# A change to a kernel

A Trainium2 kernel in raw Bass. Each change is traced through the code before it is run; then its result is given, and at the end why.

## The inputs

The reference program's inputs, by name, type and shape:

~~~text
L0_attn_x: float32 [2, 1024, 128]
L0_attn_w_dw: float32 [128, 3]
L0_attn_w_pw: float32 [128, 128]
L0_attn_w_qkv: float32 [384, 128]
L0_attn_w_o: float32 [128, 128]
L0_attn_w_gate: float32 [128, 128]
L0_attn_b_gate: float32 [128]
L0_attn_ln_g: float32 [128]
L0_attn_ln_b: float32 [128]
L0_attn_w_moe_gate: float32 [4, 128]
L0_attn_w1: float32 [4, 512, 128]
L0_attn_b1: float32 [4, 512]
L0_attn_w2: float32 [4, 128, 512]
L0_attn_b2: float32 [4, 128]
L0_ffn_wg: float32 [128, 8]
L0_ffn_w_gate: float32 [8, 128, 512]
L0_ffn_w_down: float32 [8, 512, 128]
L0_c: float32 [2, 128]
L0_wmod: float32 [128, 768]
~~~

## The kernel

This version passes the check below. Parts that the changes do not touch are left out, as marked.

~~~python
from contextlib import ExitStack
import concourse.bass as bass
from concourse import mybir
F32 = mybir.dt.float32
F32R = mybir.dt.float32r
BF16 = mybir.dt.bfloat16
U32 = mybir.dt.uint32
ALU = mybir.AluOpType
ACT = mybir.ActivationFunctionType
AX = mybir.AxisListType
P = 128
BATCH, SEQ, D = 2, 1024, 128
TOKENS = BATCH * SEQ
TILES = TOKENS // P
BT = 4
NBLK = TILES // BT
W = BT * P
TPB = SEQ // P
# ... lines 19 to 21 left out
HEADS = 16
DH = D // HEADS
M1 = DH + 1
CH = M1 * D
NH9 = M1 * HEADS
E1 = 4
# ... lines 28 to 41 left out
def block_kernel(nc, x, small, proj, wmod, w1, w2, b2, w_up, w_down, const, cmask, out):
    with ExitStack() as ctx:
        def sb(name, shape, dt=F32):
            return ctx.enter_context(nc.sbuf_tensor(name, shape, dt))
        def sem(name):
            return ctx.enter_context(nc.semaphore(name))
# ... lines 48 to 60 left out
        w2_sb = sb("w2_sb", [P, E1, FC, D])
# ... lines 62 to 66 left out
        x_sb = sb("x_sb", [P, TILES, D])
        x2 = sb("x2", [P, TILES, D])
        h3r = sb("h3r", [P, TILES, ROW])
# ... lines 70 to 79 left out
        vx = sb("vx", [P, 2, BT, NH9])
        rot_b = sb("rot_b", [P, BT, 2 * D])
        phi = sb("phi", [P, 2, BT, 2 * D])
        kv = sb("kv", [P, 2, DH * D])
# ... lines 84 to 87 left out
        rden = sb("rden", [P, 2, HEADS])
# ... lines 89 to 100 left out
        mv = [sb(f"mv{i}", [P, TILES, 2]) for i in range(3)]
        ve = [sb(f"ve{i}", [P, TILES]) for i in range(3)]
        rstd = [sb(f"rstd{i}", [P, TILES]) for i in range(3)]
        shift = [sb(f"shift{i}", [P, TILES]) for i in range(2)]
# ... lines 105 to 120 left out
        ohb = sb("ohb", [P, TILES, 2 * E2], BF16)
        before = sb("before", [P, NG, 2 * E2], BF16)
        chose = sb("chose", [P, 2 * E2])
        exps = sb("exps", [P, TILES, 2])
        loc = sb("loc", [P, 3, BT])
        dest = sb("dest", [P, TILES, 2])
        past = sb("past", [P, 2, BT])
        dest_i = sb("dest_i", [P, TILES, 2], U32)
        count = sb("count", [P, E2])
        addr = sb("addr", [P, 4, BT])
        back_i = sb("back_i", [P, E2, BT], U32)
        back = wide[:, 0:TILES * 2 * D].rearrange("p (k t d) -> p k t d", t=TILES, k=2)
        second, trash, in_first, row_w = (
            acc[:, 0, i * E2 * BT:(i + 1) * E2 * BT].rearrange("p (e t) -> p e t", e=E2) for i in range(4))
        def gate_rows(e):
            return (conv if e % 2 == 0 else diff)[:].rearrange("p (t d) -> p t d", t=BT)
        def rows(e):
            return phi[:, e % 2].rearrange("p t d -> p (t d)")[:, 0:BT * ROW].rearrange("p (t d) -> p t d", t=BT)
        L = lambda n: [sem(f"{n}_{i}") for i in range(NBLK)]
        x_in = L("x_in")
        small_in, mod_in, proj_in, w2_in, wd_in = (sem(n) for n in ("small_in", "mod_in", "proj_in", "w2_in", "wd_in"))
        wst_in = [sem(f"wst_in_{i}") for i in range(3)]
        w_high, w_split = sem("w_high"), sem("w_split")
        zero_ready, zeroed = sem("zero_ready"), sem("zeroed")
        sc_ready, scb_ready, mod_ps, mod_ready = (sem(n) for n in ("sc_ready", "scb_ready", "mod_ps", "mod_ready"))
        pads_ready, v_ones = sem("pads_ready"), sem("v_ones")
        modb_ready, rot0_ready, exp0_ready, phi0_ready = (
            sem(n) for n in ("modb_ready", "rot0_ready", "exp0_ready", "phi0_ready"))
        dve_step, pool_step = sem("dve_step"), sem("pool_step")
        var_ready = [sem(f"var{i}_ready") for i in range(3)]
        rstd_ready = [sem(f"rstd{i}_ready") for i in range(3)]
        xh_ready, hT_ps, hT_ready, taps_ready, conv0_ready, conv_ready, pw_ps, x1_ready, diff_ready = (
            sem(n) for n in ("xh_ready", "hT_ps", "hT_ready", "taps_ready", "conv0_ready", "conv_ready", "pw_ps", "x1_ready",
# ... lines 154 to 161 stand in the diff
                             "h2T_ready", "h2_split"))
        mix_ps, mix_shift, mix_exp, mix_ready, gwT_ps, gwT_ready, b2_ps, acc_ready, x3_ready, h2_high = (
            sem(n) for n in ("mix_ps", "mix_shift", "mix_exp", "mix_ready", "gwT_ps", "gwT_ready", "b2_ps",
                             "acc_ready", "x3_ready", "h2_high"))
        up_ps, hid_ready, down_ps, down_added, last_ps, last_added = (
            sem(n) for n in ("up_ps", "hid_ready", "down_ps", "down_added", "last_ps", "last_added"))
        h3_ready, h3T_ps, h3T_ready, route_ps, route_shift, route_exp, onehot_ready, before_ready, pos_ps, dest_ready = (
            sem(n) for n in ("h3_ready", "h3T_ps", "h3T_ready", "route_ps", "route_shift", "route_exp",
                             "onehot_ready", "before_ready", "pos_ps", "dest_ready"))
        firsts_in = sem("firsts_in")
        seconds_in = [sem(f"seconds_in_{q}") for q in range(NG)]
        rows_in = [sem(f"rows_in_{e}") for e in range(E2)]
        rowsT_ps, rowsT_hi, rowsT_lo, eup_ps, ehid_ready, edown_ps, eout_ready, back_i_ready = (
            sem(n) for n in ("rowsT_ps", "rowsT_hi", "rowsT_lo", "eup_ps", "ehid_ready", "edown_ps", "eout_ready",
                             "back_i_ready"))
# ... lines 177 to 182 stand in the diff
        HALF_BANKS = ((7, 2), (3, 4))
        LAST_BANKS = (6, 7, 0, 1)
        def live(blk):
            return 0 <= blk < NBLK
        def qkv_bank(t):
            blk, j = divmod(t, BT)
            return ((B_Q, B_KV, B_KV + 1, B_M), (B_Q, B_UP[0], B_UP[1], B_Q))[min(blk, 1)][j] if blk < 3 else B_Q
        def pw_bank(blk):
            return B_DN if 1 <= blk <= 2 else B_D
        def route_bank(q):
            return B_D if q < LAST - 1 else B_Q
        def mix_bank(e):
            return B_DN
        def cols(ap, blk, pad):
            o = pad + (blk % BPB) * W
            return ap[:, blk // BPB, o:o + W]
        def wait_phi(engine, t):
            if t == 0:
# ... lines 201 to 206 stand in the diff
            return ap[:, blk * BT:(blk + 1) * BT]
        def group(ap, g):
            t, n = GROUPS[g]
            return ap[:, t:t + n]
        def hidden(e, c):
            if e < NBLK * E1 - 2:
                return hid[:, e % 2, c, :]
            if e == NBLK * E1 - 2:
                return kv[:].rearrange("p i n -> p (i n)")[:, c * W:(c + 1) * W]
            half = (rot_b, qk)[c // 2]
            return half[:].rearrange("p t d -> p (t d)")[:, c % 2 * W:(c % 2 + 1) * W]
        def xstage(e):
            return (xh if e % 2 == 0 else xm)[:]
        def gelus(act, e):
            for c in range(FC):
                u = e * FC + c
                act.wait_ge(eup_ps, u + 1)
                if e >= 2 and c == 0:
                    act.wait_ge(edown_ps, 2 * (e - 1))
                if e < 2 and c == 0:
                    act.wait_ge(last_ps, 4)
                nc.scalar.activation(hid[:, e % 2, c, :], ps[:, 2 + c, :], ACT.Gelu).then_inc(ehid_ready, 1)
        def load_back(engine, k):
            for half in chosen_written:
                engine.wait_ge(half, 16 * BT * E2 // 2)
            cv = chosen[0:2 * TOKENS, :].rearrange("(k b p t) d -> p k b (t d)", k=2, b=NBLK, p=P)
            for b in range(NBLK):
                engine.dma_start(tiles(back[:, k], b).rearrange("p t d -> p (t d)"), cv[:, k, b]) \
# ... lines 235 to 237 left out
        def _(sp):
# ... lines 239 to 250 left out
            sp.dma_start(w2_sb[:], w2).then_inc(w2_in, 16)
            sp.dma_start(b2_sb[:], b2).then_inc(w2_in, 16)
# ... lines 253 to 263 left out
            sp.wait_ge(firsts_in, 16 * TILES)
# ... lines 265 to 278 left out
        def _(pool):
# ... lines 280 to 289 left out
            for par in range(2):
                for j in range(BT):
                    last = g.memset(vx[:, par, j, DH * HEADS:NH9], 1.0)
# ... lines 293 to 300 left out
            def inv_std(i, blk):
                pool.wait_ge(var_ready[i], blk + 1)
                a = step(g.tensor_scalar(tiles(ve[i], blk), tiles(mv[i], blk)[:, :, 1], LN_EPS, None, ALU.add))
                a = step(g.tensor_scalar(tiles(shift[i], blk), tiles(mv[i], blk)[:, :, 0], -1.0, None, ALU.mult))
                pool.wait_ge(pool_step, a)
                ins = g.tensor_tensor(tiles(rstd[i], blk), tiles(ve[i], blk), mhalf[:], ALU.pow)
                pool.wait_ge(pool_step, step(ins))
                g.tensor_tensor(tiles(shift[i], blk), tiles(shift[i], blk), tiles(rstd[i], blk), ALU.mult) \
                    .then_inc(rstd_ready[i], 1)
            def split(k):
                hi, lo = (w[:, k % E1, :] for w in up_weights(k))
                pool.wait_ge(w_high, k + 1)
                g.tensor_tensor(lo, wst[:, k % E1, :], hi.bitcast(F32), ALU.subtract).then_inc(w_split, 1)
            def difference(blk):
                pool.wait_ge(x1_ready, blk + 1)
                if blk >= 1:
                    pool.wait_ge(og_ps, blk)
                g.tensor_tensor(diff[:], cols(x1T, blk, 1), cols(x1T, blk, 0), ALU.subtract) \
                    .then_inc(diff_ready, 1)
            def residual3(blk):
                pool.wait_ge(down_added, (blk + 1) * E1)
                ga = modb[:, blk // BPB, 0, None, :].broadcast_to([P, BT, D])
                pool.wait_ge(pool_step, step(g.tensor_tensor(acc[:], acc[:], ga, ALU.mult)))
                g.tensor_tensor(tiles(x_sb, blk), acc[:], tiles(x_sb, blk), ALU.add).then_inc(x3_ready, 1)
            def rotate_sum(blk):
# ... lines 326 to 331 stand in the diff
                                     in_=h3r[:, t, :], in_offset=None).then_inc(done, 16)
            def scatters(q, which=(1, 0), j0=0, j1=BT):
                t0, n = GROUPS[q]
                pool.wait_ge(dest_ready, q + 1)
                for k in which:
                    if k == 0 and q >= 1 and j0 == 0:
                        pool.wait_ge(seconds_in[q - 1], 16 * GROUPS[q - 1][1])
                    for t in range(t0 + j0, t0 + min(n, j1)):
                        scatter(k, t, firsts_in if k == 0 else seconds_in[q])
            inv_std(0, 0)
            inv_std(0, 1)
            for s in range(STEPS):
                b, f = divmod(s, BT)
                if f == 3 and b >= 2 and live(b + 1):
                    rotate_sum(b + 1)
                if f == 2 and live(b - 1):
                    inv_std(1, b - 1)
                if f == 2 and b < 2:
                    rotate_sum(b + 1)
                if f == 0 and live(b - 3):
                    residual3(b - 3)
                if f == 1 and live(b - 3):
                    inv_std3(b - 3)
                if f == 1 and b - 4 == 1:
                    scatters(1, (1,))
                if f == 2 and live(b + 2):
# ... lines 358 to 365 stand in the diff
                    scatters(1, (0,))
            scatters(LAST - 1, (1,), 0, 3)
            inv_std3(LAST)
            scatters(LAST - 1, (1,), 3, 4)
            scatters(LAST - 1, (0,), 0, 2)
            inv_std3(LAST + 1)
            scatters(LAST - 1, (0,), 2, 4)
            scatters(LAST)
            scatters(LAST + 1)
            for e in range(E1):
                split(2 * E1 + e)
            for e in range(E2):
                for j in range(BT):
                    pool.wait_ge(eout_ready, BT * e + j + 1)
                    g.indirect_dma_start(out=chosen, out_offset=bass.IndirectOffsetOnAxis(back_i[:, e, j:j + 1], 0),
                                         in_=xstage(e)[:, j, :], in_offset=None).then_inc(chosen_written[e % 2], 16)
        @block.scalar
        def _(act):
            a_ = nc.scalar
            act.wait_ge(small_in, 48)
            a_.activation(scT[:], s_sb[:, S_C:S_C + 2], ACT.Silu).then_inc(sc_ready, 1)
            def normalise(i, blk, src, dst, done):
                act.wait_ge(rstd_ready[i], blk + 1)
                for j in range(BT):
# ... lines 390 to 398 left out
            def high_part(k):
                act.wait_ge(wst_in[k // E1], 16)
                if k == E1:
                    act.wait_ge(zeroed, 16 * (E2 + BT))
                if k == 2 * E1:
                    act.wait_ge(up_ps, NBLK * E1 * FC)
                a_.activation(up_weights(k)[0][:, k % E1, :], wst[:, k % E1, :], ACT.Copy).then_inc(w_high, 1)
# ... lines 406 to 411 left out
                    act.wait_ge(h2T_ps, blk)
                normalise(1, blk, x2, xm, xm_ready)
            def hT_evac(blk):
                b = blk // BPB
                act.wait_ge(hT_ps, blk + 1)
                if blk == 0:
                    act.wait_ge(mod_ready, 1)
                    act.wait_ge(pads_ready, 1)
                a_.activation(cols(hT, blk, 2), ps[:, B_D, :], ACT.Identity, bias=modT[:, 0, b:b + 1],
                              scale=modT[:, 1, b:b + 1]).then_inc(hT_ready, 1)
                if blk == LAST:
                    act.wait_ge(hT_ready, blk + 1)
                    a_.activation(conv[:], cols(hT, blk, 0), ACT.Copy, scale=s_sb[:, S_DW:S_DW + 1]) \
                        .then_inc(conv0_ready, 1)
            def x1_evac(blk):
                act.wait_ge(pw_ps, blk + 1)
                ins = a_.activation(cols(x1T, blk, 1), ps[:, pw_bank(blk), :], ACT.Copy)
                if blk % BPB == 0:
                    ins = a_.activation(x1T[:, blk // BPB, 0:1], ps[:, pw_bank(blk), 0:1], ACT.Copy)
                ins.then_inc(x1_ready, 1)
            def qkv_evac(t):
                blk, j = t // BT, t % BT
                act.wait_ge(qkv_ps, t + 1)
# ... lines 435 to 441 stand in the diff
                              ps[:, qkv_bank(t), 2 * D:3 * D].rearrange("p (h m) -> p m h", m=DH), ACT.Copy) \
                    .then_inc(qkv_ready, 1)
            def phi_exp(blk):
                act.wait_ge(rot_ready, blk + 1)
                if blk >= 1:
                    act.wait_ge(phi_ready, blk)
                a_.activation(rot_b[:], phi[:, blk % 2], ACT.Exp)
                a_.activation(qk[:], phi[:, blk % 2], ACT.Relu).then_inc(exp_ready, 1)
            def qT_evac(t):
                act.wait_ge(qT_ps, t + 1)
                if t >= 2:
                    act.wait_ge(tail_ps, t - 1)
                a_.activation(qT[:, t % 2, :], ps[:, B_Q, 384:512], ACT.Copy).then_inc(qT_ready, 1)
            def attT_evac(t):
                blk, j = t // BT, t % BT
                act.wait_ge(attT_ps, t + 1)
                if j == 0 and blk >= 1:
                    act.wait_ge(x2_ps, blk)
                a_.activation(attT[:, j * P:(j + 1) * P], ps[:, B_Q, 384:512], ACT.Copy).then_inc(attT_ready, 1)
            def gate_evac(blk):
                act.wait_ge(og_ps, blk + 1)
                if blk >= 1:
                    act.wait_ge(x2T_ready, blk)
# ... lines 465 to 489 left out
            def silu(u):
# ... lines 491 to 494 left out
                if e == NBLK * E1 - 2:
                    act.wait_ge(tail_ps, TILES)
# ... lines 497 to 520 left out
            a_.activation(rot_b[:, 0], phi[:, 0, 0], ACT.Exp)
            a_.activation(qk[:, 0], phi[:, 0, 0], ACT.Relu).then_inc(exp0_ready, 1)
# ... lines 523 to 525 left out
            a_.activation(rot_b[:, 1:], phi[:, 0, 1:], ACT.Exp)
            a_.activation(qk[:, 1:], phi[:, 0, 1:], ACT.Relu).then_inc(exp_ready, 1)
            for s in range(STEPS):
                b, f = divmod(s, BT)
# ... lines 530 to 534 left out
                def query(s):
                    if s < TILES:
                        qT_evac(s)
                def attended(s):
                    if 1 <= s <= TILES:
# ... lines 540 to 568 left out
                    if b >= 2 and live(b - 1):
                        xhat2(b - 1)
                    silus(0)
                    if live(b - 3):
                        h3T_evac(b - 3)
                    query(s)
                    if b == 1:
                        xhat2(0)
                    if live(b - 1):
                        h2T_evac(b - 1)
                    silus(2)
                    attended(s)
                if f == 3:
                    query(s)
                    if b + 2 == LAST:
                        xhat(LAST)
                    silus(0)
                    if live(b - 3):
                        route_exps(b - 3)
                    if live(b + 1):
                        phi_exp(b + 1)
                    if live(b - 1):
                        mix_exps(b - 1)
                    silus(2)
# ... lines 593 to 600 stand in the diff
            for q in range(LAST, NG):
                h3T_evac(q)
                route_exps(q)
            for e in range(E2):
                act.wait_ge(rowsT_ps, e + 1)
                if e >= 2:
                    act.wait_ge(eup_ps, FC * (e - 1))
                a_.activation(h2h[:, e % 2, :], ps[:, e % 2, :], ACT.Copy).then_inc(rowsT_hi, 1)
                if e >= 1:
                    gelus(act, e - 1)
            gelus(act, E2 - 1)
            load_back(a_, 1)
        @block.vector
        def _(dve):
            v = nc.vector
            n = [0]
            def step(ins):
                n[0] += 1
                ins.then_inc(dve_step, 1)
                return n[0]
            def after(k=None):
                dve.wait_ge(dve_step, n[0] if k is None else k)
            v.memset(hT[:, :, 0:2], 0.0).then_inc(pads_ready, 1)
            statistics = []
# ... lines 625 to 634 left out
            def modulation():
                dve.wait_ge(sc_ready, 1)
                v.tensor_copy(scb[:], scT[:, :, None].broadcast_to([P, 2, P])).then_inc(scb_ready, 1)
                v.tensor_scalar(hbg[:], s_sb[:, S_BG:S_BG + 1], 0.5, None, ALU.mult)
# ... lines 639 to 641 left out
            def residual_scales():
                dve.wait_ge(modb_ready, 1)
                v.tensor_scalar(modb[:, :, 2, :], modb[:, :, 2, :], 1.0, None, ALU.add)
                for m in (0, 3):
                    s = modb[:, :, m, :]
                    t0, t1 = gtmp[:, 0], gtmp[:, 1]
                    step(v.tensor_scalar(t0, s, -1.0, None, ALU.mult))
# ... lines 649 to 652 left out
                    step(v.tensor_scalar(t0, s, 0.0, 2.0, ALU.is_ge, ALU.mult))
# ... lines 654 to 656 left out
                    step(v.tensor_tensor(s, t0, t1, ALU.mult))
                    after()
            def ln1(blk):
                dve.wait_ge(x_in[blk], 16)
                stats(0, blk, tiles(x_sb, blk))
            def tap_weights():
                dve.wait_ge(proj_in, 16)
                for k in range(2):
                    v.tensor_scalar(taps[:, k, :], proj_sb[:, 0:P], s_sb[:, S_DW + k:S_DW + k + 1], None, ALU.mult)
                v.scalar_tensor_tensor(taps[:, 2, :], proj_sb[:, 0:P], s_sb[:, S_DW + 2:S_DW + 3], ident,
                                       ALU.mult, ALU.add).then_inc(taps_ready, 1)
            def conv_taps(blk):
                dve.wait_ge(conv0_ready, 1)
                h = hT[:, blk // BPB, (blk % BPB) * W:(blk % BPB) * W + W + 2]
                step(v.scalar_tensor_tensor(conv[:], h[:, 1:1 + W], s_sb[:, S_DW + 1:S_DW + 2], conv[:],
                                            ALU.mult, ALU.add))
                after()
                v.scalar_tensor_tensor(conv[:], h[:, 2:2 + W], s_sb[:, S_DW + 2:S_DW + 3], conv[:],
                                       ALU.mult, ALU.add).then_inc(conv_ready, 1)
            def residual1(blk):
                dve.wait_ge(pw_ps, blk + 1)
                v.tensor_tensor(cols(x1T, blk, 1), ps[:, pw_bank(blk), :], cols(hT, blk, 2), ALU.add) \
                    .then_inc(x1_ready, 1)
            def rotate(blk):
                dve.wait_ge(qkv_ready, BT * blk + BT)
# ... lines 682 to 688 stand in the diff
                i = (blk % BPB * BT + j0) * DH
                cs, sn = (c_sb[:, c + i:c + i + nj * DH].rearrange("p (t e) -> p t e", t=nj)[:, :, None, :]
                          .broadcast_to([P, nj, 2 * HEADS, DH]) for c in (C_COS, C_SIN))
                q4 = qk[:, j0:j1].rearrange("p t (h e) -> p t h e", e=DH)
                v.tensor_tensor(phi[:, blk % 2, j0:j1].rearrange("p t (h e) -> p t h e", e=DH), q4, cs, ALU.mult)
                pair = lambda ap: ap.rearrange("p t h (f two) -> p t h f two", two=2)
                return v.tensor_tensor(pair(rot_b[:, j0:j1].rearrange("p t (h e) -> p t h e", e=DH)),
                                       pair(q4)[:, :, :, :, ::-1], pair(sn), ALU.mult)
            def first_features():
                dve.wait_ge(qkv_ready, 1)
                step(rotated(0, 0, 1))
                after()
                v.tensor_tensor(phi[:, 0, 0], phi[:, 0, 0], rot_b[:, 0], ALU.add).then_inc(rot0_ready, 1)
                dve.wait_ge(exp0_ready, 1)
                v.scalar_tensor_tensor(phi[:, 0, 0], rot_b[:, 0], 1.0, qk[:, 0], ALU.min, ALU.add) \
                    .then_inc(phi0_ready, 1)
                outer(0)
                dve.wait_ge(qkv_ready, BT)
                step(rotated(0, 1, BT))
                after()
                v.tensor_tensor(phi[:, 0, 1:], phi[:, 0, 1:], rot_b[:, 1:], ALU.add).then_inc(rot_ready, 1)
                dve.wait_ge(exp_ready, 1)
                v.scalar_tensor_tensor(phi[:, 0, 1:], rot_b[:, 1:], 1.0, qk[:, 1:], ALU.min, ALU.add) \
                    .then_inc(phi_ready, 1)
            def feature(blk):
                dve.wait_ge(exp_ready, blk + 1)
                v.scalar_tensor_tensor(phi[:, blk % 2], rot_b[:], 1.0, qk[:], ALU.min, ALU.add).then_inc(phi_ready, 1)
            def outer(t):
                blk, j = t // BT, t % BT
                wait_phi(dve, t)
                if t == 0:
                    dve.wait_ge(v_ones, 1)
                    dve.wait_ge(qkv_ready, 1)
                else:
# ... lines 723 to 733 stand in the diff
                q_ = phi[:, t // BT % 2, j, 0:D]
                dve.wait_ge(cum_ps, t + 1)
                if t >= 1:
                    dve.wait_ge(att_ready, t)
                v.tensor_tensor(qp[:, 0:DH * D].rearrange("p (m c) -> p m c", m=DH),
                                ps[:, B_KV:B_KV + 2, :].rearrange("p b (m c) -> p (b m) c", m=4),
                                q_[:, None, :].broadcast_to([P, DH, D]), ALU.mult).then_inc(cum_read, 1)
                dve.wait_ge(tail_ps, t + 1)
                a = step(v.tensor_tensor(qp[:, DH * D:CH], ps[:, B_M, 0:D], q_, ALU.mult))
                if not lastt:
                    v.tensor_tensor(state[:], ps[:, B_M, 2 * D + 16:2 * D + 16 + NH9], headmask, ALU.mult) \
                        .then_inc(state_ready, 1) if t <= TPB else state_add(t)
                else:
                    v.tensor_copy(state[0:1, 0:1], state[0:1, 0:1]).then_inc(state_ready, 1)
                dve.wait_ge(cum_read, t + 1)
                after(a)
                a = step(v.tensor_reduce(nd[:, 0, :], qp[:].rearrange("p (c d) -> p c d", d=DH), AX.X, ALU.add))
                if t == BT + 2:
                    split2(0)
                after(a)
                if first:
                    r, ins = 0, v.tensor_scalar(rden[:, 0, :], nd[:, 0, D:NH9], DEN_EPS, None, ALU.add)
                else:
# ... lines 757 to 759 left out
                ins.then_inc(tail_read, 1)
                dve.wait_ge(tail_read, t + 1)
                a = step(v.reciprocal(rden[:, 1, :], rden[:, 0, :]))
                after(a)
                if t >= 2:
                    dve.wait_ge(attT_ps, t - 1)
                v.tensor_tensor(att[:, t % 2, :].rearrange("p (h m) -> p m h", m=DH),
                                nd[:, r, 0:D].rearrange("p (m h) -> p m h", m=DH),
                                rden[:, 1, None, :].broadcast_to([P, DH, HEADS]), ALU.mult).then_inc(att_ready, 1)
            def state_add(t):
                a = step(v.tensor_tensor(gtmp[:, 0, 0:2].rearrange("p a d -> p (a d)")[:, 0:NH9],
                                         ps[:, B_M, 2 * D + 16:2 * D + 16 + NH9], headmask, ALU.mult))
                after(a)
                v.tensor_tensor(state[:], gtmp[:, 0, 0:2].rearrange("p a d -> p (a d)")[:, 0:NH9], state[:],
                                ALU.add).then_inc(state_ready, 1)
            def residual2(blk):
# ... lines 776 to 778 left out
                step(v.scalar_tensor_tensor(x2T[:], gate[:], 1.0, ps[:, B_D, :], ALU.add, ALU.mult))
                after()
                v.scalar_tensor_tensor(x2T[:], x2T[:], 0.5, cols(x1T, blk, 1), ALU.mult, ALU.add) \
# ... lines 782 to 791 left out
            def mix_a(blk):
# ... lines 793 to 796 left out
                v.tensor_tensor(sm[:], lp, sm_r[:, 0, :, None].broadcast_to([P, BT, E1]), ALU.subtract) \
                    .then_inc(mix_shift, 1)
            def mix_b(blk):
# ... lines 800 to 806 left out
                v.tensor_tensor(gwp[:, blk % 2, 0:BT * E1].rearrange("p (t e) -> p t e", t=BT), sm[:],
                                sm_r[:, 1, :, None].broadcast_to([P, BT, E1]), ALU.mult).then_inc(mix_ready, 1)
# ... lines 809 to 815 left out
            def add_expert(e):
                dve.wait_ge(down_ps, e + 1)
                for j in range(BT):
                    c = j * E1 + e % E1
                    last = v.scalar_tensor_tensor(acc[:, j, :], ps[:, mix_bank(e), j * D:(j + 1) * D],
                                                  gwp[:, e // E1 % 2, c:c + 1], acc[:, j, :], ALU.mult, ALU.add)
                last.then_inc(down_added, 1)
                dve.wait_ge(down_added, e + 1)
            def add_last(h, i):
                dve.wait_ge(last_ps, 2 * h + i + 1)
                for e in range(NBLK * E1 - E1 + 2 * i, NBLK * E1 - E1 + 2 * i + 2):
                    for j in (2 * h, 2 * h + 1):
                        n = (e % 2 * 2 + j % 2) * D
                        c = j * E1 + e % E1
                        last = v.scalar_tensor_tensor(acc[:, j, :], ps[:, HALF_BANKS[h][i], n:n + D],
                                                      gwp[:, LAST % 2, c:c + 1], acc[:, j, :], ALU.mult, ALU.add)
# ... lines 832 to 835 left out
            def residual3(q):
                t, n = GROUPS[q]
                a_, ga = acc[:, t % BT:t % BT + n], modb[:, t // TPB, 0, None, :].broadcast_to([P, n, D])
                step(v.tensor_tensor(a_, a_, ga, ALU.mult))
# ... lines 840 to 852 left out
            def norm3(q):
                t0, n = GROUPS[q]
                b = t0 // TPB
                dve.wait_ge(rstd_ready[2], q + 1)
                for t in range(t0, t0 + n):
                    step(v.scalar_tensor_tensor(h3[:, t, :], x_sb[:, t, :], mv[2][:, t, 0:1], modb[:, b, 2, :],
                                                ALU.subtract, ALU.mult))
                after()
                for t in range(t0, t0 + n):
                    last = v.scalar_tensor_tensor(h3[:, t, :], h3[:, t, :], rstd[2][:, t:t + 1], modb[:, b, 1, :],
                                                  ALU.mult, ALU.add)
                last.then_inc(h3_ready, 1)
            def bc(ap):
                return ap[:, :, None].broadcast_to([P, ap.shape[1], E2])
            def route_a(q):
# ... lines 868 to 883 left out
                expert = c_sb[:, None, None, C_EXP:C_EXP + E2].broadcast_to([P, n, 2, E2])
                a = step(v.tensor_tensor(o.rearrange("p t (k e) -> p t k e", k=2), expert,
                                         ex[:, :, 0:n].rearrange("p k t -> p t k")[:, :, :, None].broadcast_to([P, n, 2, E2]),
# ... lines 887 to 894 left out
            def route_b(q):
                n = GROUPS[q][1]
                tail = group(h3r, q)
                v.tensor_copy(tail[:, :, D], group(c_sb[:, C_TOK:C_TOK + TILES], q))
                for k, base in ((0, 0), (1, CAP - 1)):
                    v.tensor_scalar(group(exps, q)[:, :, k], ex[:, k, 0:n], float(CAP), float(base), ALU.mult, ALU.add)
                dve.wait_ge(route_exp, q + 1)
                step(v.tensor_scalar(tail[:, :, D + 1], tail[:, :, D + 2], -0.5, 0.5, ALU.mult, ALU.add))
                after()
            def route_c(q):
# ... lines 905 to 908 left out
                firsts = ps[:, B_D, None, BT * 2 * E2:BT * 2 * E2 + E2].broadcast_to([P, n, E2])
                step(v.tensor_tensor(rt[:, 0:2, 0:n], pp, o, ALU.mult))
                step(v.tensor_tensor(rt[:, 2, 0:n], firsts, o[:, 1], ALU.mult))
# ... lines 912 to 918 left out
                v.tensor_scalar(past[:, 0, 0:n], loc[:, 0, 0:n], float(CAP), float(SLOTS), ALU.is_ge, ALU.mult)
# ... lines 920 to 922 left out
                step(v.tensor_scalar(past[:, 1, 0:n], past[:, 1, 0:n], float(CAP), float(SLOTS), ALU.is_ge, ALU.mult))
# ... lines 924 to 927 left out
            def slot_kinds():
                slot = c_sb[:, None, C_SLOT:C_SLOT + BT].broadcast_to([P, E2, BT])
                step(v.tensor_tensor(second, slot, count[:, :, None].broadcast_to([P, E2, BT]), ALU.is_ge))
                after()
                step(v.scalar_tensor_tensor(trash, second, -float(TOKENS),
                                            c_sb[:, C_TRASH:].rearrange("p (e t) -> p e t", e=E2), ALU.mult, ALU.add))
                after()
            def row_addresses(e):
                dve.wait_ge(rows_in[e], 16)
                number, w_first, w_diff = (rows(e)[:, :, D + i] for i in range(3))
                step(v.scalar_tensor_tensor(addr[:, 0, :], second[:, e, :], float(TOKENS), number, ALU.mult, ALU.add))
                v.tensor_scalar(in_first[:, e, :], number, float(SEQ), None, ALU.is_le)
                step(v.scalar_tensor_tensor(addr[:, 1, :], number, 0.0, trash[:, e, :], ALU.is_equal, ALU.mult))
                step(v.tensor_tensor(addr[:, 2, :], second[:, e, :], w_diff, ALU.mult))
# ... lines 942 to 944 left out
                after()
                v.tensor_copy(back_i[:, e, :], addr[:, 3, :]).then_inc(back_i_ready, 1)
                dve.wait_ge(back_i_ready, e + 1)
            ln1(0)
            dve.wait_ge(small_in, 48)
            modulation()
            tap_weights()
            ln1(1)
            first_features()
            for s in range(STEPS):
                b, f = divmod(s, BT)
                if f == 1 and live(b - 2):
                    acc_start(b - 2)
                if 0 <= s - LAG - 2 < LAST * E1 and f != 0:
                    add_expert(s - LAG - 2)
                if f == 2 and b == NBLK + 1:
                    add_last(0, 0)
                if f == 1 and b + 1 == LAST:
                    residual1(b + 1)
                if f == 2 and b < 2:
                    rotate(b + 1)
                if f == 3:
                    if live(b - 1):
# ... lines 968 to 974 stand in the diff
                if s < TILES:
                    attend(s)
                if f == 0:
                    if live(b - 1):
                        residual2(b - 1)
                    if live(b - 3):
                        dve.wait_ge(x3_ready, b - 2)
                        stats3(b - 3)
                    if live(b - 4):
                        route_c(b - 4)
                if f == 1:
                    if live(b - 1):
                        ln2(b - 1)
                    if live(b + 2):
                        ln1(b + 2)
                    if live(b - 3):
                        norm3(b - 3)
                    if b == 2:
                        residual_scales()
                if f == 2:
                    if b >= 2 and live(b - 1):
                        split2(b - 1)
                    if live(b - 3):
# ... lines 998 to 1036 left out
            def row_gates(e):
                if e >= 2:
                    dve.wait_ge(eout_ready, BT * (e - 1))
                for j in range(BT):
                    last = v.scalar_tensor_tensor(gate_rows(e)[:, j, :], gtmp[:, 0, 0, :], in_first[:, e, j:j + 1],
                                                  modb[:, 1, 3, :], ALU.mult, ALU.add)
# ... lines 1043 to 1047 left out
            for e in range(E2):
# ... lines 1049 to 1054 left out
                for j in range(BT):
# ... lines 1056 to 1061 left out
                    v.scalar_tensor_tensor(xstage(e)[:, j, :], ps[:, bank, j * D:(j + 1) * D], row_w[:, e, j:j + 1],
                                           gate_rows(e)[:, j, :], ALU.mult, ALU.mult).then_inc(eout_ready, 1)
# ... lines 1064 to 1073 left out
        def _(pe):
# ... lines 1075 to 1101 left out
            def pointwise(blk):
                if blk < LAST:
                    pe.wait_ge(hT_ready, blk + 1)
                    if blk == 0:
                        pe.wait_ge(taps_ready, 1)
                    claim(pw_bank(blk), x1_ready, blk + 1)
                    for k in range(3):
                        last = mm(ps[:, pw_bank(blk), :], taps[:, k, :], cols(hT, blk, k), start=(k == 0), stop=(k == 2))
                    last.then_inc(pw_ps, 1)
                    return
                pe.wait_ge(conv_ready, 1)
                claim(pw_bank(blk), x1_ready, blk + 1)
                mm(ps[:, pw_bank(blk), :], proj_sb[:, 0:P], conv[:]).then_inc(pw_ps, 1)
            def qkv(t):
                blk = t // BT
                pe.wait_ge(x1_ready, blk + 1)
                bank = qkv_bank(t)
                claim(bank, qkv_ready, t + 1)
                o = 1 + (t % TPB) * P
                mm(ps[:, bank, 0:3 * D], x1T[:, blk // BPB, o:o + P], proj_sb[:, P:4 * P]).then_inc(qkv_ps, 1)
            def q_transpose(t):
                wait_phi(pe, t)
                claim(B_Q, qT_ready, t + 1)
                m.transpose(ps[:, B_Q, 384:512], phi[:, t // BT % 2, t % BT, 0:D], ident).then_inc(qT_ps, 1)
# ... lines 1126 to 1132 stand in the diff
                mm(ps[:, B_KV + 1, :], tri, kv_[:, 512:1024]).then_inc(cum_ps, 1)
                claim(B_M, tail_read, t + 1)
                if t % TPB != TPB - 1:
                    sums = 0 < t < TPB
                    mm(ps[:, B_M, 2 * D + 16:2 * D + 16 + NH9], phi[:, blk % 2, j, D:2 * D], vx[:, blk % 2, j, :],
                       stop=not sums)
                if t % TPB != 0:
                    pe.wait_ge(qT_ready, t + 1)
                    pe.wait_ge(state_ready, t)
                    if t < TPB - 1:
                        mm(ps[:, B_M, 2 * D + 16:2 * D + 16 + NH9], ident, state[:], start=False)
                    mm(ps[:, B_M, D:D + NH9], qT[:, t % 2, :], state[:])
                mm(ps[:, B_M, 0:D], tri, phi[:, blk % 2, j, D:2 * D]).then_inc(tail_ps, 1)
            def att_transpose(t):
                pe.wait_ge(att_ready, t + 1)
                claim(B_Q, attT_ready, t + 1)
                m.transpose(ps[:, B_Q, 384:512], att[:, t % 2, :], ident).then_inc(attT_ps, 1)
            def out_and_gate(blk):
                pe.wait_ge(attT_ready, BT * (blk + 1))
                pe.wait_ge(diff_ready, blk + 1)
                claim(B_D, x2T_ready, blk + 1)
                mm(ps[:, B_D, :], proj_sb[:, 4 * P:5 * P], attT[:])
                claim(B_Q, gate_ready, blk + 1)
                mm(ps[:, B_Q, :], proj_sb[:, 5 * P:6 * P], diff[:]).then_inc(og_ps, 1)
# ... lines 1157 to 1172 left out
            def mix_bias(blk):
                pe.wait_ge(gwT_ready, blk + 1)
                if blk == 0:
                    pe.wait_ge(w2_in, 32)
# ... lines 1177 to 1248 left out
                    mm(o, ones, ohb[:, t, :], start=(t == t0), stop=False)
                mm(o, ones, before[:, q, :], start=False).then_inc(pos_ps, 1)
            def warm(products, bank=B_M):
                if bank in freed:
                    pe.wait_ge(*freed[bank])
                for _ in range(products):
                    mm(ps[:, bank, 0:2 * P], ones, cm_sb[:].rearrange("p m n -> p (m n)"))
            pe.wait_ge(small_in, 48)
            modulation()
            warm(7)
            transposes(B_D, xh, xh_ready, 1, hT_ps, hT_ready)
            modulation_rows()
            pointwise(0)
            for j in range(BT):
                qkv(j)
            for s in range(STEPS):
                b, f = divmod(s, BT)
                e = s - LAG
                def ups(c0):
                    if 0 <= e < NBLK * E1:
                        for c in range(c0, c0 + 2):
                            up(e * FC + c)
                def downs(ahead=0):
# ... lines 1272 to 1277 stand in the diff
                        last_downs(0, k)
                def attention(order):
                    for part in order:
                        if part == "q" and s < TILES:
                            q_transpose(s)
                            if s in (0, 3, 4):
                                warm((8, 0, 0, 14, 10)[s], B_DN)
                        if part == "a" and 1 <= s <= TILES:
                            att_transpose(s - 1)
                        if part == "p" and s < TILES:
                            prefix(s)
                if f == 0:
                    if live(b + 1):
                        transposes(B_D, xh, xh_ready, b + 2, hT_ps, hT_ready)
                    ups(0)
                    attention("q")
                    if live(b - 2):
                        mix_weights_transpose(b - 2)
                    downs()
                    attention("pa")
                    if b == 0:
                        warm(8, B_DN)
                    if live(b - 1):
# ... lines 1301 to 1409 left out
def kernel(**inputs):
# ... lines 1411 to 1433 left out
    const[:, C_BD:C_BD + NH9] = (i // DH)[:, None] == np.arange(NH9) % HEADS
    inv = (f(1) / f(10000) ** (np.arange(0, DH, 2, dtype=f) / f(DH))).astype(f)
    theta = (np.arange(SEQ, dtype=f)[:, None] * inv).astype(f)
    cos = np.repeat(np.cos(theta), 2, axis=1).reshape(TPB, P, DH).transpose(1, 0, 2)
    sin = (np.repeat(np.sin(theta), 2, axis=1) * np.tile([-1, 1], DH // 2)).reshape(TPB, P, DH).transpose(1, 0, 2)
    const[:, C_COS:C_COS + TPB * DH] = cos.reshape(P, -1)
    const[:, C_SIN:C_SIN + TPB * DH] = sin.reshape(P, -1)
    const[:, C_EXP:C_EXP + E2] = np.arange(E2)
    t = np.arange(TILES)
    const[:, C_TOK:C_TOK + TILES] = t // BT * W + i[:, None] * BT + t % BT + 1
# ... lines 1444 to 1456 left out
~~~

## The check

Each version is built for the chip and then run in the instruction-level simulator with its race detector on. The run must end, and the outputs must be finite and agree with the reference within bounds. A version can fail by a data race, a semaphore race, a deadlock, NaN or inf, wrong values, a read of memory that it has not written, or a refusal by the build. The simulator fills memory that was never written with NaN and refuses most reads of bytes that still belong to an earlier tile. The race detector takes semaphore waits and drains, with what follows from them, as order. Queue order serves between TensorE's matmuls and transposes, except in the row-tile case below; on another engine it does not order a compute instruction's write after an earlier compute instruction's read, whatever the distance. It also counts as data races, when nothing orders them, two engines on one PSUM bank and 32-partition quadrant, reads included; two matmuls from different row tiles of one tiling mode into one bank and quadrant; and two Pool instructions in which different Q7 cores both read or both write the same 16 partitions, the cores being counted from each operand's start partition. A wait on an engine's compute instruction covers its earlier compute instructions. Most reads of SBUF or PSUM bytes last written under another tensor's name are refused, padding included.

## Change 1, to the kernel above

~~~diff
--- before.py
+++ after.py
@@ -154,8 +154,8 @@
                              "diff_ready"))
         qkv_ps, qkv_ready, rot_parts, rot_ready, exp_ready, phi_ready = (
             sem(n) for n in ("qkv_ps", "qkv_ready", "rot_parts", "rot_ready", "exp_ready", "phi_ready"))
-        kv_ready, cum_ps, tail_ps, qT_ps, qT_ready, cum_read, tail_read, state_ready, att_ready, attT_ps, attT_ready = (
-            sem(n) for n in ("kv_ready", "cum_ps", "tail_ps", "qT_ps", "qT_ready", "cum_read", "tail_read",
+        kv_pool, kv_ready, cum_ps, tail_ps, qT_ps, qT_ready, cum_read, tail_read, state_ready, att_ready, attT_ps, attT_ready = (
+            sem(n) for n in ("kv_pool", "kv_ready", "cum_ps", "tail_ps", "qT_ps", "qT_ready", "cum_read", "tail_read",
                              "state_ready", "att_ready", "attT_ps", "attT_ready"))
         og_ps, gate_ready, x2T_ready, x2_ps, x2_ready, xm_ready, h2T_ps, h2T_ready, h2_split = (
             sem(n) for n in ("og_ps", "gate_ready", "x2T_ready", "x2_ps", "x2_ready", "xm_ready", "h2T_ps",
@@ -177,6 +177,7 @@
         chosen_written = [sem(f"chosen_written_{i}") for i in range(2)]
         back_in = [L(f"back_in{k}") for k in range(2)]
         comb_ready, stored = sem("comb_ready"), sem("stored")
+        POOL_OUTER = range(1, TPB)
         LAG = BT + 3
         STEPS = NBLK * E1 + LAG
         LAST = NBLK - 1
@@ -201,6 +202,21 @@
                 engine.wait_ge(phi0_ready, 1)
             else:
                 engine.wait_ge(phi_ready, t // BT + 1)
+        def wait_outer(engine, t):
+            if t in POOL_OUTER:
+                engine.wait_ge(kv_pool, t)
+            else:
+                engine.wait_ge(kv_ready, 1 if t == 0 else t - len(POOL_OUTER) + 1)
+        def wait_outers(engine, blk):
+            engine.wait_ge(kv_pool, min(BT * (blk + 1) - 1, len(POOL_OUTER)))
+            engine.wait_ge(kv_ready, max(1, BT * (blk + 1) - len(POOL_OUTER)))
+        def outer_operands(t):
+            blk, j = divmod(t, BT)
+            k_ = phi[:, blk % 2, j, D:2 * D].rearrange("p (h d) -> p h d", h=HEADS)[:, None, :, :] \
+                .broadcast_to([P, DH, HEADS, DH])
+            v_ = vx[:, blk % 2, j, 0:D].rearrange("p (m h) -> p m h", m=DH)[:, :, :, None] \
+                .broadcast_to([P, DH, HEADS, DH])
+            return kv[:, t % 2, :].rearrange("p (m h d) -> p m h d", m=DH, h=HEADS), k_, v_
         def up_weights(k):
             return (wuh, wul) if k // E1 == 1 else (w1h, w1l)
         def tiles(ap, blk):
@@ -326,6 +342,13 @@
                 pool.wait_ge(rot_parts, blk)
                 a = phi[:, blk % 2]
                 g.tensor_tensor(a, a, rot_b[:], ALU.add).then_inc(rot_ready, 1)
+            def outer_pool(t):
+                wait_phi(pool, t)
+                pool.wait_ge(qkv_ready, BT * (t // BT) + BT)
+                if t >= 2:
+                    pool.wait_ge(tail_ps, t - 1)
+                o_, k_, v_ = outer_operands(t)
+                g.tensor_tensor(o_, k_, v_, ALU.mult).then_inc(kv_pool, 1)
             def scatter(k, t, done):
                 g.indirect_dma_start(out=line,
                                      out_offset=bass.IndirectOffsetOnAxis(dest_i[:, t, k:k + 1], 0),
@@ -358,8 +381,14 @@
                     inv_std(0, b + 2)
                 if f == 3 and live(b):
                     difference(b)
-                if s < 2 * E1:
+                if s == 0:
+                    outer_pool(1)
+                if s < E1:
                     split(s)
+                if 2 * E1 <= s < 3 * E1:
+                    split(s - E1)
+                for t in {0: (2,), 1: (3,), 3: (4, 5), 4: (6,), 5: (7,)}.get(s, ()):
+                    outer_pool(t)
                 if f == 2 and b - 4 == 0:
                     scatters(0)
                 if f == 2 and b - 4 == 1:
@@ -435,7 +464,7 @@
                 if j == 0 and blk >= 1:
                     act.wait_ge(phi_ready, blk)
                 if j == 0 and blk >= 2:
-                    act.wait_ge(kv_ready, BT * (blk - 1))
+                    wait_outers(act, blk - 2)
                     act.wait_ge(tail_ps, BT * (blk - 1))
                 a_.activation(qk[:, j, :], ps[:, qkv_bank(t), 0:2 * D], ACT.Copy)
                 a_.activation(vx[:, blk % 2, j, 0:D].rearrange("p (m h) -> p m h", m=DH),
@@ -593,8 +622,10 @@
                     attended(s)
                     if b + 2 < LAST:
                         xhat(b + 2)
-                if s < 2 * E1:
+                if s < E1:
                     high_part(s)
+                if 2 * E1 <= s < 3 * E1:
+                    high_part(s - E1)
             route_exps(LAST - 1)
             for e in range(E1):
                 high_part(2 * E1 + e)
@@ -682,7 +713,7 @@
                 dve.wait_ge(phi_ready, blk)
                 if blk >= 2:
                     dve.wait_ge(tail_ps, BT * (blk - 1))
-                    dve.wait_ge(kv_ready, BT * (blk - 1))
+                    wait_outers(dve, blk - 2)
                 rotated(blk, 0, BT).then_inc(rot_parts, 1)
             def rotated(blk, j0, j1):
                 nj = j1 - j0
@@ -723,11 +754,7 @@
                     dve.wait_ge(qkv_ready, BT * blk + BT)
                 if t >= 2:
                     dve.wait_ge(tail_ps, t - 1)
-                k_ = phi[:, blk % 2, j, D:2 * D].rearrange("p (h d) -> p h d", h=HEADS)[:, None, :, :] \
-                    .broadcast_to([P, DH, HEADS, DH])
-                v_ = vx[:, blk % 2, j, 0:D].rearrange("p (m h) -> p m h", m=DH)[:, :, :, None] \
-                    .broadcast_to([P, DH, HEADS, DH])
-                o_ = kv[:, t % 2, :].rearrange("p (m h d) -> p m h d", m=DH, h=HEADS)
+                o_, k_, v_ = outer_operands(t)
                 v.tensor_tensor(o_, k_, v_, ALU.mult).then_inc(kv_ready, 1)
             def attend(t):
                 j, first, lastt = t % BT, t % TPB == 0, t % TPB == TPB - 1
@@ -968,7 +995,7 @@
                         mix_a(b - 1)
                     if b == 0:
                         feature(b + 1)
-                if s + 1 < TILES and (f != 3 or b == 0):
+                if s + 1 < TILES and (f != 3 or b == 0) and s + 1 not in POOL_OUTER:
                     outer(s + 1)
                 if f == 0 and b + 1 == LAST:
                     conv_taps(b + 1)
@@ -1126,7 +1153,7 @@
             def prefix(t):
                 blk, j = t // BT, t % BT
                 kv_ = kv[:, t % 2, :]
-                pe.wait_ge(kv_ready, t + 1)
+                wait_outer(pe, t)
                 claim(B_KV, cum_read, t + 1)
                 claim(B_KV + 1, cum_read, t + 1)
                 mm(ps[:, B_KV, :], tri, kv_[:, 0:512])
@@ -1272,6 +1299,8 @@
                     k = e - 1 + ahead
                     if 0 <= k < LAST * E1:
                         bank = mix_bank(k)
+                        if k == 0:
+                            pe.wait_ge(w2_in, 32)
                         claim(bank, down_added, k + 1)
                         down(bank, w2_sb[:, k % E1], hid[:, k % 2], down_ps, hid_ready, k * FC)
                     if LAST * E1 <= k < NBLK * E1:
~~~

### Trace

1. The diff in order.
- Semaphore `kv_pool` is added. `POOL_OUTER = range(1, TPB)` is tiles 1..7, since TPB = 1024/128 = 8.
- `wait_outer`, `wait_outers` and `outer_operands` are new helpers over `kv`, `phi`, `vx`, `kv_pool` and `kv_ready`.
- Pool gains `outer_pool(t)`, which writes `kv[:, t % 2]`.
- Pool calls tile 1 before `split(0)`, then 2 at s=0, 3 at s=1, 4 and 5 at s=3, 6 at s=4 and 7 at s=5. Splits 4..7 move from s=4..7 to s=8..11.
- ACT: `qkv_evac` uses `wait_outers`, and `high_part` 4..7 moves to s=8..11.
- DVE: `rotate` uses `wait_outers`, `outer` takes shared operands, and the loop skips tiles 1..7.
- PE: `prefix` uses `wait_outer`, and `downs` waits `w2_in` at 32 when k is 0.

2. Counts. Pool issues tiles 1,2,...,7 in order, so tile t brings `kv_pool` to t. DVE issues 0,8,9,...,15, so `kv_ready` is 1 after tile 0, 2 after tile 8 and 9 after tile 15. `wait_outer` asks `t - 7 + 1`: 2 for t=8 and 9 for t=15. `wait_outers(.,0)` asks `min(3,7)`=3 and `max(1,-3)`=1. `wait_outers(.,1)` asks 7 and `max(1,1)`=1. Both are exact for blocks 0 and 1, the only ones asked for (blk 2 and 3 minus 2).

3. Does the DVE loop still produce tile 8? The printed call has `f != 3 or b == 0`, so at s=7 (b=1, f=3) it was never made here. The calls for tiles 8 and 12 stand in left-out lines. The new condition only removes s+1 in 1..7, with s=3 included through `b == 0`. Tiles 9..11 and 13..15 remain.

4. Operands on Pool. `o_` is [P,8,16,8] over 1024 floats of `kv`; `k_` and `v_` broadcast in one free dim each, three free dims in all. All lie in SBUF and start at partition 0, so every Q7 core keeps its own 16 partitions, and PSUM is not touched. The type is the F32 that DVE used; the bytes written are the same slice.

5. RAW of the inputs. `outer_pool(1)` waits `phi_ready` at 1, given by the last `scalar_tensor_tensor` of `first_features` over `phi[:, 0, 1:]`, and `qkv_ready` at 4, which covers `vx` of tiles 0..3. Tiles 4..7 wait `phi_ready` 2 and `qkv_ready` 8. The read of `vx` stops at D = 128, so the ones from column 128 are not needed by this product. PE does read them in `prefix`. Is `v_ones` still ahead of PE? `outer(0)` on DVE waits `v_ones`, and `prefix(0)` waits `kv_ready` 1, so yes.

6. WAR and WAW on `kv`. Tile 2 goes to slot 0 after `tail_ps` 1: prefix(0) finished its reads of slot 0 and had itself waited for DVE tile 0. Tile 7 goes to slot 1 after `tail_ps` 6, hence after prefix(5). The hand-over back: DVE tile 8 waits `tail_ps` 7, so prefix(6) is done, and it waited `kv_pool` 6, which orders Pool's slot 0 write. Tile 9 waits `tail_ps` 8, behind `kv_pool` 7. Late reuse of `kv` by `hidden` waits `tail_ps` TILES. Closed.

7. WAR on `phi` and `vx`. `rotate(2)` at s=6 rewrites `phi[:, 0]`, read by Pool tiles 1..3; it waits `kv_pool` 3 and `tail_ps` 4. `rotate(3)` waits `kv_pool` 7. `qkv_evac` with j=0 for blk 2 and 3 waits the same pair before `vx` is rewritten. `rotate_sum(2)` on Pool follows `rot_parts`, set after the DVE wait.

8. What did DVE lose with tiles 1..7? Each `outer` waited `phi_ready`, which also ordered DVE's own write of `phi` before the read `q_` in `attend`. Is `q_` of tile 4 now read too early? `attend(4)` waits `cum_ps` 5, from prefix(4), which waited `kv_pool` 4, which follows Pool's wait for `phi_ready` 2. The order survives through two engines. Tiles 1..3 go the same way with `phi_ready` 1.

9. What did PE lose? `kv_ready` t+1 used to cover all DVE work before `outer(t)`. `prefix(t)` overwrites B_KV behind `cum_read` and B_M behind `tail_read`; the DVE reads of `state` columns in `attend(t-1)` precede its `tail_read` increment on the same engine. `state` has its own `state_ready`. Nothing printed leaned on the older coverage.

10. Deadlock at the start. Pool's `outer_pool(1)` precedes `split(0)`. It needs `first_features`, whose Pool inputs (`v_ones`, `inv_std(0, .)`) come before the Pool loop. Then `split(0)` needs `high_part(0)` at the end of ACT s=0, and tile 2 needs prefix(0). Of Pool's tiles, prefix(1) needs only tile 1, `kv_pool` 1. Prefix(2) needs tile 2, so it depends on the end of ACT s=0. Prefix(3) needs tile 3, behind `split(1)` and the end of ACT s=1. The printed ACT work at s=1 needs attT of tile 0, which PE makes without tile 2. No cycle.

11. Middle: s=2 and s=3. Pool s=2 runs `rotate_sum(1)`, `inv_std(0,2)` and `split(2)`. At s=3 it runs `difference(0)` and `split(3)`, which needs the end of ACT s=3: `phi_exp(1)` (`rot_ready` 2, already given), `attended(3)` (att of tile 2), `xhat(2)` (`rstd_ready[0]` 3, given at s=2). None needs tile 4. Tiles 4 and 5 then need `feature(1)`, `tail_ps` 3 and 4; prefix(3) needs `kv_pool` 3 from s=1. DVE's `feature(1)` stands before `attend(3)` and waits only for `exp_ready` 2.

12. s=4 to s=6. Tile 6 needs prefix(4), which needs `kv_pool` 4. Tile 7 needs prefix(5), with `kv_pool` 5. Pool's next duties, `inv_std(1,0)`, `rotate_sum(2)` and `inv_std(0,3)` at s=6, come after, and their readers are `xhat2(0)` at s=6 and `phi_exp(2)` and `xhat(3)` at s=7. `out_and_gate(0)` needs `difference(0)`, issued before tile 4. No cycle.

13. Moved splits. k = 4..7 now run at s=8..11 on both engines, so `w_high` k+1 and the split order stay equal. At s=11 Pool does `rotate_sum(3)` and `difference(2)` before `split(7)`, so ACT's `phi_exp(3)` is fed before ACT is waited for. All are out before k=8. `up` for the first experts at s=7 uses w1h/w1l, whose splits 0..3 are done by s=3. The SP waits on `w_split` and the PE waits before `wuh` are left out.

14. `w2_in` at 32. Two DMAs give 16 each, so 32 is reachable. `downs` with k=0 falls at s=8 (e=1). Could SP be holding the w2 load behind a split now at s=11? The SP lines before it are left out; nothing printed puts it there. The wait itself adds order to the read of `w2_sb`, ahead of the later wait in `mix_bias(0)`.

15. Weighing. The riskiest new access is Pool's read of `phi` and `vx` against their reuse by blocks 2 and 3, closed by `engine.wait_ge(kv_pool, min(...))` in `wait_outers`. The cross-engine reuse of `kv` is closed by `tail_ps` with `wait_outer`. Residual risk is a hidden `kv_ready` count or a hidden SP order around `w_split`, either of which would hang. No printed line shows a fault, so the forecast is a pass.

Verdict before the run: it passes the check (chance of passing: 82 in 100).

### Result

The version passed the check. It also gave the right result on a Trainium2 chip.

## Why change 1 passed

A near version failed with a data race:

~~~text
RaceCondition: Single-core race (core 0)
READ(w2_sb) without proper synchronization with prior op WRITE(w2_sb) that updates w2_in to 16, but this READ only waited on w2_in >= 0. The prior op is SDMA packets on HWDGE queue of SP (qSPDynamicHW) engines 0,1,2,3,4,5,6,7,8,9,10,11,12,13,14,15 (#10 on engine 0).
Prior Instruction I-62 :  SP DMACopy out=[dt.float32@w2_sb_set:[[2048, 128], [1, 2048]]] in=[dt.float32@in_w2_set:[[2048, 128], [1, 2048]]] queue=qSPDynamicHW mode=Copy oob_is_err=True cce_op=AluOpType.bypass single_packet=False ant_dge_precooked=True  update:S[w2_in]+=16
[cut]
~~~

From that version to this one:

~~~diff
--- before.py
+++ after.py
@@ -1300,4 +1300,6 @@
                     if 0 <= k < LAST * E1:
                         bank = mix_bank(k)
+                        if k == 0:
+                            pe.wait_ge(w2_in, 32)
                         claim(bank, down_added, k + 1)
                         down(bank, w2_sb[:, k % E1], hid[:, k % 2], down_ps, hid_ready, k * FC)
~~~

The most fragile place is PE's first read of `w2_sb`, in `down(bank, w2_sb[:, k % E1], ...)` at k = 0. `if k == 0: pe.wait_ge(w2_in, 32)` keeps it right. The w2 and b2 loads give 16 each, so 32 is reachable and means both have landed; PE's later reads follow the wait. The near version lacks only that wait. Its message names READ(w2_sb) against the SP DMA that raises `w2_in` to 16, with the read having waited for 0.

The older kernel lacked the line too. Likely an indirect order served there: ACT's `high_part(4)` ran at s=4, waited `wst_in[1]` and stood ahead of the activations feeding `down` at s=8. The change moves it to the end of s=8. The SP order of those loads and the body of `silu` are left out, so this link is inferred. The Trainium skill's DMA page says a semaphore write lands only after every earlier write from that SDMA engine, which could carry such cover if the later load used all the engines.

The deciding rule, from the check's text and that page, is that for an SP load read on all its partitions a reader needs order from the DMA's full completion count, or from that of a later load on the same queue that uses all the engines of the first. The Pool products hold separately through `kv_pool`, `tail_ps` and `wait_outers`.

The trace in hindsight. The forecast was right. Steps 2, 6 and 7 decided the Pool part: `kv_pool` reaches 7, `kv_ready` reaches 9, and `rotate(2)` waits 3 and 4. Step 14 saw the wait ahead of the w2 read, yet treated it as added order and did not ask what had ordered that read before. Step 13 followed the moved splits without asking what ACT's earlier `wst_in[1]` wait had covered. Step 15 therefore named the `phi` and `vx` reuse as riskiest. Steps 3, 13 and 14 rested partly on left-out lines, and step 9's "Nothing printed leaned" on printed lines alone. The pass settles the doubts about a hidden `kv_ready` count and an SP hang.

To carry over. When a change moves work that contains a DMA wait to a later step, check every later reader of data loaded earlier on that queue for its own wait on that load's full completion count, or for other order that still follows from semaphore waits.
